# A change to a kernel

A Trainium2 kernel in raw Bass. Each change is traced through the code before it is run; then its result is given, and at the end why.

## The inputs

The reference program's inputs, by name, type and shape:

~~~text
L0_attn_emb: float32 [8, 256, 128]
L0_attn_W1: float32 [128, 128]
L0_attn_W2: float32 [128, 128]
L0_attn_W3: float32 [128, 128]
L0_attn_Wo: float32 [128, 128]
L0_ffn_Wqkv: float32 [6, 128, 3072]
L0_ffn_q_scale: float32 [6, 64]
L0_ffn_k_scale: float32 [6, 64]
L0_ffn_Wo: float32 [6, 1024, 128]
L0_ffn_ln_g: float32 [6, 128]
L0_ffn_ln_b: float32 [6, 128]
L0_ffn_W1: float32 [6, 128, 682]
L0_ffn_b1: float32 [6, 682]
L0_ffn_W2: float32 [6, 341, 128]
L0_ffn_b2: float32 [6, 128]
L0_c: float32 [8, 128]
L0_wmod: float32 [128, 768]
~~~

## The kernel

This version passes the check below. Parts that the changes do not touch are left out, as marked.

~~~python
from contextlib import ExitStack
import concourse.bass as bass
from concourse import mybir
ACT = mybir.ActivationFunctionType
ALU = mybir.AluOpType
AX = mybir.AxisListType
F32 = mybir.dt.float32
BF16 = mybir.dt.bfloat16
P = 128
B, N, E = 8, 256, 128
T = B * N
DEPTH = 6
AH, AD = 8, 16
AG = E // AD
AT = N // AH
H, D = 16, 64
INNER = H * D
W = 32
SPAN = 96
# ... lines 20 to 22 left out
ON = 66
OW = 96
HID = 341
HT = [(0, 128), (128, 128), (256, HID - 256)]
CH = 512
NC = T // CH
HP = N + 1
NEG = -1e30
CREDIT = 4
C_ID, C_MEAN, C_SUM2, C_MASK, C_ROPE, C_ROPE1 = 0, 128, 256, 384, 384 + 2 * SPAN, 384 + 2 * SPAN + 2 * 4 * D
C_END = C_ROPE1 + AG * AT
L_G, L_B, L_B2, L_BA, L_BG, L_END = 0, 1, 2, 3, 6, 9
def build(nc, xT, w1s, w2s, w3T, woT, cT, wmod, wqkv, scales, wo, params, w1, w2, consts, out):
    with ExitStack() as ctx:
        def sb(name, shape, dt=F32):
            return ctx.enter_context(nc.sbuf_tensor(name, shape, dt))
        def sem(name):
            return ctx.enter_context(nc.semaphore(name))
        cst = sb("cst", [P, C_END])
        ident = cst[:, C_ID:C_ID + P]
        mean_w = cst[:, C_MEAN:C_MEAN + P]
# ... lines 44 to 46 left out
        x1 = sb("x1", [P, T])
        h0 = sb("h0", [P, B * HP])
        h1 = sb("h1", [P, B * HP])
        mod = sb("mod", [P, 6, B])
        gate = sb("gate", [P, 2, B])
        wqkv_sb = sb("wqkv_sb", [P, 3 * INNER])
        wo_sb = sb("wo_sb", [P, INNER // P, E])
        w1_sb = sb("w1_sb", [P, 2 * HID])
        w2_sb = sb("w2_sb", [P, 3, E])
        par = sb("par", [P, L_END])
        scl = sb("scl", [P, 4, D])
        rope = sb("rope", [P, U, 4, D])
        k_t = sb("k_t", [P, U, H // 2, 2, SPAN])
        v_sb = sb("v_sb", [P, U, 2, H * VD + OW - VD])
        x_u = sb("x_u", [P, U, P])
        norm2 = sb("norm2", [P, 2 * H])
        norml = sb("norml", [P, 2 * H])
# ... lines 64 to 69 stand in the diff
            for s in shape:
                n *= s
            assert at + n <= 15 * 1024
            v = arena[:, at:at + n]
            if len(shape) == 2:
                v = v.rearrange("p (a b) -> p a b", a=shape[0])
            elif len(shape) == 3:
                v = v.rearrange("p (a b c) -> p a b c", a=shape[0], b=shape[1])
            return v
        t_cos = take(0, 2, INNER)
        t_sin = take(2048, 2, INNER)
        sq = take(4096, 2, INNER)
        q_t = take(6144, H // 2, P)
        s_sb = take(7168, 2, HC, SPAN)
# ... lines 84 to 96 stand in the diff
        a_raw = take(10240, 2, CH)
        a_w1 = take(11264, AG, 2 * AD)
        a_w2 = take(11520, AG, 2 * AD)
        a_w3 = take(11776, E)
        a_wo = take(11904, E)
        a_cT = take(12032, B)
        a_sil = take(12040, B)
        a_wm = take(12288, 6 * E)
        a_qs = sb("a_qs", [P, 2, P])
# ... lines 106 to 112 left out
        a_nmax = sb("a_nmax", [P, 8])
        a_den = sb("a_den", [P, 8])
        a_rden = sb("a_rden", [P, 8])
        ps = ctx.enter_context(nc.psum_tensor("ps", [P, 8, 512], F32))
        def pair_of_banks(g):
            return ps[:, 2 * g:2 * g + 2, :]
        names = """
        const_loaded x_loaded a_loaded mod_loaded w_a_loaded w_f_loaded w_q_loaded zeroed bf_ready
        silu_e silu_1 silu_r silu_ready mod_mm mod_ready gate_abs gate_sign
# ... lines 122 to 131 stand in the diff
        def ln_tensor(pe, src, ready, k):
            for c in range(NC):
                ready(pe, c)
# ... lines 135 to 170 stand in the diff
            sp.dma_start(cst[:, :], consts).then_inc(s["const_loaded"], 16)
            sp.dma_start(x1[:, :], xT).then_inc(s["x_loaded"], 16)
            sp.dma_start(a_cT, cT).then_inc(s["mod_loaded"], 16)
            sp.dma_start(a_wm, wmod).then_inc(s["mod_loaded"], 16)
            sp.dma_start(a_w1, w1s).then_inc(s["a_loaded"], 16)
            sp.dma_start(a_w2, w2s).then_inc(s["a_loaded"], 16)
            sp.dma_start(a_w3, w3T).then_inc(s["a_loaded"], 16)
            sp.dma_start(a_wo, woT).then_inc(s["a_loaded"], 16)
            sp.wait_ge(s["a_turned"], CREDIT + 32)
            with sp.Fori(0, DEPTH) as layer:
                sp.wait_ge(s["v_proj"], CREDIT + 16 * layer)
                sp.dma_start(wqkv_sb[:, :], wqkv[layer, :, :]).then_inc(s["w_q_loaded"], 16)
                sp.wait_ge(s["rope_ready"], CREDIT + layer)
                sp.dma_start(scl[:, :, :], scales[layer, :, :].unsqueeze(0).to_broadcast([P, 4, D]))\
                  .then_inc(s["w_q_loaded"], 16)
                sp.wait_ge(s["projected"], CREDIT + 16 * layer)
                sp.dma_start(wo_sb[:, :, :], wo[layer, :, :].rearrange("(c p) e -> p c e", p=P))\
                  .then_inc(s["w_a_loaded"], 16)
                sp.wait_ge(s["f_done"], CREDIT + NC * layer)
                sp.dma_start(w1_sb[:, :], w1[layer, :, :]).then_inc(s["w_f_loaded"], 16)
                sp.dma_start(w2_sb[:, 0:2, :], w2[layer, 0:256, :].rearrange("(c p) e -> p c e", p=P))\
# ... lines 192 to 200 stand in the diff
            pool.memset(v_sb[:, :, :, :], 1.0).then_inc(s["zeroed"], 1)
            pool.memset(k_t[:, :, :, :, :], 0.0).then_inc(s["zeroed"], 1)
            with pool.Fori(0, 2) as bb:
                with pool.Fori(0, AH) as head:
                    i = pool.snap(bb * AH + head)
                    col = pool.snap(bb * N + head * AT)
                    pool.wait_ge(s["a_scored"], CREDIT + 2 * i)
                    pool.wait_ge(s["a_k_ready"], AG)
                    for c in range(2):
                        pool.tensor_copy(a_qs[:, c, :].rearrange("p (g t) -> p g t", g=AG),
                                         a_q[:, :, bass.ds(col + 16 * c, 16)]).then_inc(s["a_staged"], 1)
                    pool.tensor_copy(a_ks[:, :].rearrange("p (g t) -> p g t", g=AG),
                                     a_k[:, :, bass.ds(col, AT)]).then_inc(s["a_staged"], 1)
# ... lines 214 to 217 left out
            pool.wait_ge(s["h0_ready"], B)
            def rotate(pair, m):
                n = 2 * pair + m
                for j in range(2):
                    pool.wait_ge(s["roped"], CREDIT + 4 * n + 2 * j + 2)
                    pool.tensor_tensor(t_cos[:, j, :], t_cos[:, j, :], t_sin[:, j, :], ALU.add)\
                        .then_inc(s["rope_added"], 1)
                pool.wait_ge(s["inverted"], CREDIT + n + 1)
                pool.wait_ge(s["rope_added"], CREDIT + 2 * n + 2)
# ... lines 227 to 247 stand in the diff
            pe.wait_ge(s["silu_ready"], 1)
            for k in range(6):
                mm = pe.matmul(ps[:, 7, B * k:B * k + B], a_wm[:, E * k:E * k + E], a_sil, start=True, stop=True)
            mm.then_inc(s["mod_mm"], 1)
            pe.wait_ge(s["mod_ready"], 1)
            pe.wait_ge(s["const_loaded"], 16)
# ... lines 254 to 256 left out
            pe.wait_ge(s["ln_scaled"], B)
            pe.wait_ge(s["a_loaded"], 64)
            for n, w in enumerate((a_w1, a_w2)):
                for g in range(AG):
# ... lines 261 to 263 left out
                    for j in range(4):
                        mm = pe.matmul(ps[32 * j:32 * j + 32, i % 4, :], w[:, g, :],
# ... lines 266 to 275 left out
            with pe.Fori(0, 2 * AH) as i:
                pe.wait_ge(s["a_staged"], 7 * i + 7)
                pe.wait_ge(s["a_v_ready"], CREDIT + 4 * i)
                for j in range(4):
                    mm = pe.matmul(ps[:, 6, P * j:P * j + P], a_hs[:, j, :, :].rearrange("p r t -> p (r t)"),
                                   a_w3, start=True, stop=True)
                mm.then_inc(s["a_v_mm"], 1)
                for half in range(2):
                    pe.wait_ge(s["a_exped"], CREDIT + 8 * i)
                    for q in range(4):
                        j, c = 2 * half + q // 2, q % 2
                        mm = pe.matmul(ps[:, 2 * half + q // 2, N * c:N * c + N],
# ... lines 288 to 290 left out
                for half in range(2):
                    pe.wait_ge(s["a_exped"], CREDIT + 8 * i + 4 * half + 4)
                    pe.wait_ge(s["a_pt_ready"], CREDIT + 2 * i + half)
                    for q in range(4):
                        for kh in range(2):
                            mm = pe.transpose(ps[:, 4 + q // 2, P * (2 * (q % 2) + kh):][:, 0:P],
# ... lines 297 to 317 left out
            def q_k(pair, m):
                n = 2 * pair + m
                pe.wait_ge(s["x_staged"], CREDIT + 2 * n + 2)
                for j, done in ((0, "q_proj"), (1, "k_proj")):
                    if j == 0:
                        pe.wait_ge(s["q_copied"], CREDIT + n)
                    else:
                        pe.wait_ge(s["k_copied"], CREDIT + 5 * pair + 3 * m)
                    for c in range(2):
                        mm = pe.matmul(ps[:, 2 * j + c, :], x_u[:, m, :],
                                       wqkv_sb[:, INNER * j + 512 * c:][:, 0:512], start=True, stop=True)
                    mm.then_inc(s[done], 1)
            def v(pair, m):
                n = 2 * pair + m
                pe.wait_ge(s["roped"], CREDIT + 4 * n + 2)
                pe.wait_ge(s["squared"], CREDIT + 2 * n + 2)
                for c in range(2):
                    mm = pe.matmul(ps[:, c, :], x_u[:, m, :], wqkv_sb[:, 2 * INNER + 512 * c:][:, 0:512],
                                   start=True, stop=True)
                mm.then_inc(s["v_proj"], 1)
# ... lines 338 to 350 left out
            def scores(pair, m):
# ... lines 352 to 354 left out
                for g in range(2):
# ... lines 356 to 359 left out
                    for c in range(2):
# ... lines 361 to 363 left out
                        for hh in range(4):
                            h = HC * g + 2 * hh + c
                            r = D * c
                            for j in range(2):
                                mm = pe.matmul(ps[64 * j:64 * j + 64, 4 + 2 * g + c, SPAN * hh:SPAN * hh + SPAN],
# ... lines 369 to 373 left out
            def turn_p(pair, m):
                n = 2 * pair + m
                for g in range(2):
                    pe.wait_ge(s["exped"], CREDIT + 2 * n + g + 1)
                    pe.wait_ge(s["centred"], CREDIT + 2 * n + g + 1)
                    for hh in range(HC):
                        mm = pe.transpose(ps[0:SPAN, 4 + 2 * g + hh // 4, P * (hh % 4):][:, 0:P],
                                          s_sb[:, g, hh, :], ident)
                    mm.then_inc(s["p_turned"], 1)
            def attend(pair, m):
                n = 2 * pair + m
                pe.wait_ge(s["v_copied"], CREDIT + 7 * pair + 3 + 4 * m)
                for g in range(2):
                    pe.wait_ge(s["p_copied"], CREDIT + 2 * n + g + 1)
                    for hh in range(HC):
                        h = HC * g + hh
                        for j in range(2):
                            mm = pe.matmul(ps[64 * j:64 * j + 64, 4 + 2 * g + hh // 4, OW * (hh % 4):][:, 0:ON],
# ... lines 392 to 395 left out
            def project(pair, m):
                n = 2 * pair + m
                pe.wait_ge(s["o_normed"], CREDIT + 2 * n + 2)
                for c in range(H // 2):
                    mm = pe.transpose(ps[:, 4 + c // 4, P * (c % 4):][:, 0:P], o_n[:, P * c:P * c + P], ident)
                mm.then_inc(s["o_turned"], 1)
            def project_out(pair, m):
                n = 2 * pair + m
                pe.wait_ge(s["o_copied"], CREDIT + n + 1)
                for c in range(H // 2):
                    mm = pe.matmul(ps[:, 6, 0:P], wo_sb[:, c, :], o_t[:, c, :], start=(c == 0),
                                   stop=(c == H // 2 - 1))
                mm.then_inc(s["projected"], 1)
            def step(pair, m, after):
                scores(pair, m)
                if after:
                    q_k(*after)
                turn_p(pair, m)
                if after:
                    v(*after)
                attend(pair, m)
                project(pair, m)
# ... lines 418 to 466 stand in the diff
            act.wait_ge(s["mod_loaded"], 32)
            act.activation(a_sil, a_cT, ACT.Exp, scale=-1.0).then_inc(s["silu_e"], 1)
            act.wait_ge(s["mod_mm"], 1)
            act.activation(mod[:, :, :].rearrange("p k b -> p (k b)"), ps[:, 7, 0:6 * B], ACT.Copy)\
               .then_inc(s["mod_ready"], 1)
            ln_scalar(act, 0)
            for g in range(AG):
                act.wait_ge(s["a_summed"], g + 1)
                act.activation(a_k[:, g, :], ps[:, 4 + g % 2, :], ACT.Copy).then_inc(s["a_k_ready"], 1)
            with act.Fori(0, 2 * AH) as i:
                act.wait_ge(s["a_v_mm"], i + 1)
                act.wait_ge(s["a_pv"], CREDIT + i)
# ... lines 479 to 483 left out
                for half in range(2):
                    act.wait_ge(s["a_negated"], 2 * i + half + 1)
                    act.wait_ge(s["a_turned"], CREDIT + 2 * i)
                    for q in range(4):
                        k = 4 * half + q
                        act.activation(a_p[:, k, :], ps[:, 2 * half + q // 2, N * (q % 2):][:, 0:N], ACT.Exp,
                                       bias=a_nmax[:, k:k + 1], scale=AH ** -0.5,
# ... lines 491 to 498 left out
            def squares(pair, m):
                n = 2 * pair + m
                act.wait_ge(s["k_proj"], CREDIT + n + 1)
                act.wait_ge(s["normed"], CREDIT + n)
                act.activation(sq[:, 1, :], pair_of_banks(1).rearrange("p a b -> p (a b)"),
                               ACT.Square).then_inc(s["squared"], 1)
                act.wait_ge(s["roped"], CREDIT + 4 * n + 2)
                act.activation(sq[:, 0, :], pair_of_banks(0).rearrange("p a b -> p (a b)"),
                               ACT.Square).then_inc(s["squared"], 1)
# ... lines 508 to 516 left out
            def copy_q_k(pair, m):
# ... lines 518 to 524 left out
                src = pair_of_banks(1).rearrange("p a (b c) -> p (a b) c", b=4)
# ... lines 526 to 531 left out
            def copy_v(pair, m):
# ... lines 533 to 546 left out
            def exps(pair, m):
                n = 2 * pair + m
                for g in range(2):
                    act.wait_ge(s["centred"], CREDIT + 2 * n + g + 1)
                    v = s_sb[:, g, :, :].rearrange("p h k -> p (h k)")
                    act.activation(v, v, ACT.Exp).then_inc(s["exped"], 1)
            def copy_p(pair, m):
                n = 2 * pair + m
                for g in range(2):
                    act.wait_ge(s["p_turned"], CREDIT + 2 * n + g + 1)
                    act.wait_ge(s["attended"], CREDIT + 2 * n)
                    act.activation(p_t[0:SPAN, HC * g:HC * g + HC, :].rearrange("p a b -> p (a b)"),
                                   pair_of_banks(2 + g)[0:SPAN].rearrange("p a b -> p (a b)"), ACT.Copy)\
                       .then_inc(s["p_copied"], 1)
            def copy_o(pair, m):
                n = 2 * pair + m
                act.wait_ge(s["o_turned"], CREDIT + n + 1)
                act.wait_ge(s["projected"], CREDIT + n)
                act.activation(o_t.rearrange("p a b -> p (a b)"),
                               pair_of_banks(2).rearrange("p a b -> p (a b)"), ACT.Copy)\
                   .then_inc(s["o_copied"], 1)
            def step(pair, m, after):
                exps(pair, m)
                if after:
                    squares(*after)
                copy_p(pair, m)
                if after:
                    copy_v(*after)
# ... lines 575 to 608 stand in the diff
                dve.sem_inc(s[name], CREDIT)
            dve.wait_ge(s["silu_e"], 1)
            dve.tensor_scalar(a_sil, a_sil, 1.0, None, ALU.add).then_inc(s["silu_1"], 1)
            dve.wait_ge(s["silu_1"], 1)
            dve.reciprocal(a_sil, a_sil).then_inc(s["silu_r"], 1)
            dve.wait_ge(s["silu_r"], 1)
            dve.tensor_tensor(a_sil, a_sil, a_cT, ALU.mult).then_inc(s["silu_ready"], 1)
            dve.wait_ge(s["const_loaded"], 16)
            dve.tensor_copy(ident_bf[:, :], ident).then_inc(s["bf_ready"], 1)
            dve.tensor_copy(mask_bf[:, :, :, :],
                            cst[:, C_MASK:C_MASK + U * SPAN].rearrange("p (m k) -> p m k", m=U)
                            .unsqueeze(2).to_broadcast([P, U, 4, SPAN])).then_inc(s["bf_ready"], 1)
# ... lines 621 to 629 left out
            dve.wait_ge(s["gate_abs"], 4)
            for n, k in enumerate((2, 5)):
                dve.scalar_tensor_tensor(gate[:, n, :], mod[:, k, :], -1.0, gate[:, n, :], ALU.add, ALU.mult)\
                   .then_inc(s["gate_sign"], 1)
            for k in (1, 4):
                dve.tensor_scalar(mod[:, k, :], mod[:, k, :], 1.0, None, ALU.add).then_inc(s["gate_sign"], 1)
# ... lines 636 to 642 stand in the diff
                                  mod[:, 0, b:b + 1], ALU.mult, ALU.add).then_inc(s["ln_scaled"], 1)
            dve.wait_ge(s["ln_scaled"], B)
            tab = cst[:, C_ROPE1:C_ROPE1 + AG * AT].rearrange("p (g t) -> p g t", g=AG)
            for n, dst in enumerate((a_q, a_k)):
                for g in range(AG):
                    i = n * AG + g
# ... lines 649 to 685 left out
                dve.sem_inc(s["ln_scaled"], 1)
# ... lines 687 to 690 left out
            def rope_products(pair, m):
# ... lines 692 to 706 left out
            def norms(pair, m):
                n = 2 * pair + m
                dve.wait_ge(s["squared"], CREDIT + 2 * n + 2)
                dve.wait_ge(s["logged"], CREDIT + n)
                dve.tensor_reduce(norm2[:, :], sq.rearrange("p a (h d) -> p (a h) d", h=H), AX.X, ALU.add)\
                   .then_inc(s["normed"], 1)
                dve.wait_ge(s["normed"], CREDIT + n + 1)
                dve.tensor_scalar(norm2[:, :], norm2[:, :], 1e-24, None, ALU.max).then_inc(s["guarded"], 1)
# ... lines 715 to 725 left out
            def normalise(pair, m, g):
# ... lines 727 to 737 left out
            def residual(pair, b, m):
                n = 2 * pair + m
                col = b * HP + (1 + P * m)
                dve.wait_ge(s["projected"], CREDIT + n + 1)
                dve.tensor_tensor(h1[:, bass.ds(col, P)], ps[:, 6, 0:P], h0[:, bass.ds(col, P)], ALU.add)\
                   .then_inc(s["att_done"], 1)
            def stage(b, m):
                col = b * HP + P * m
                dve.tensor_scalar(x_u[0:64, m, :], h0[0:64, bass.ds(col + 1, P)], 1.0, None, ALU.mult)\
                   .then_inc(s["x_staged"], 1)
                dve.tensor_scalar(x_u[64:128, m, :], h0[64:128, bass.ds(col, P)], 1.0, None, ALU.mult)\
                   .then_inc(s["x_staged"], 1)
            def scale_q(pair, m):
                n = 2 * pair + m
                dve.wait_ge(s["inverted"], CREDIT + n + 1)
                dve.wait_ge(s["rope_added"], CREDIT + 2 * n + 1)
                q = t_cos[:, 0, :].rearrange("p (h d) -> p h d", h=H)
                dve.tensor_tensor(q, q, rnorm[:, 0:H].unsqueeze(2).to_broadcast([P, H, D]), ALU.mult)\
                   .then_inc(s["q_scaled"], 1)
            def step(pair, b, m, after, ahead=None):
                centre(pair, m, 0)
                centre(pair, m, 1)
                if after:
                    rope_products(*after)
                    norms(*after)
                if ahead:
                    dve.wait_ge(s["v_proj"], CREDIT + 2 * pair + m + 1)
                    stage(b + 1, m)
                normalise(pair, m, 0)
                normalise(pair, m, 1)
# ... lines 768 to 820 stand in the diff
    c = np.zeros((P, C_END), f)
    c[:, C_ID:C_ID + P] = np.eye(P, dtype=f)
    c[:, C_MEAN:C_MEAN + P] = f(1 / 128)
    i = np.arange(P)
    c[:, C_SUM2:C_SUM2 + P] = (i[:, None] // 32 == i[None] // 32) & (i[:, None] % 16 == i[None] % 16)
    own = np.arange(SPAN)
# ... lines 827 to 836 left out
    scale = (base[None] ** power[:, None]).astype(f)
    cos, sin = np.cos(freqs), np.sin(freqs)
    for m in range(U):
        r = slice(P * m, P * m + P)
        for k, (a, x) in enumerate(((8 * cos * scale, 1), (8 * sin * scale, -1), (cos / scale, 1), (sin / scale, -1))):
            at = C_ROPE + D * (4 * m + k)
# ... lines 843 to 887 left out
~~~

## The check

Each version is built for the chip and then run in the instruction-level simulator with its race detector on. The run must end, and the outputs must be finite and agree with the reference within bounds. A version can fail by a data race, a semaphore race, a deadlock, NaN or inf, wrong values, a read of memory that it has not written, or a refusal by the build. The simulator fills memory that was never written with NaN and refuses most reads of bytes that still belong to an earlier tile.

## Change 1, to the kernel above

~~~diff
--- before.py
+++ after.py
@@ -64,6 +64,9 @@
         rnorm = sb("rnorm", [P, 2 * H])
         rmax = sb("rmax", [P, H])
         rden = sb("rden", [P, H])
+        f_x = sb("f_x", [P, 2, CH])
+        f_sq = sb("f_sq", [P, 2, CH])
+        f_xn = sb("f_xn", [P, NC, CH])
         arena = sb("arena", [P, 15 * 1024])
         def take(at, *shape):
             n = 1
@@ -84,13 +87,11 @@
         p_t = take(8704, H, P)
         o_n = take(11264, INNER)
         o_t = take(12288, H // 2, P)
-        f_x = take(0, NC, CH)
-        f_xc = take(2048, NC, CH)
-        f_sq = take(4096, NC, CH)
-        f_r = take(6144, NC, CH)
-        f_xn = take(8192, NC, CH)
-        f_g = take(10240, 3, CH)
-        f_a = take(11776, 3, CH)
+        f_g = take(7168, 3, CH)
+        f_a = take(8704, 3, CH)
+        ln_xc = take(2048, NC, CH)
+        ln_sq = take(4096, NC, CH)
+        ln_r = take(6144, NC, CH)
         a_h = take(0, T)
         a_q = take(2048, AG, T // 4)
         a_k = take(6144, AG, T // 4)
@@ -122,10 +123,11 @@
         ln_mean ln_centred ln_squared ln_var ln_log ln_rstd ln_normed ln_scaled
         a_proj a_roped a_summed a_k_ready a_staged a_v_mm a_v_ready a_scored a_maxed a_negated a_exped
         a_turned a_pt_ready a_pv a_recip a_o_ready a_out_mm x1_ready h0_ready
-        f_shifted f_up f_gated f_prod f_down f_done
+        f_lower f_upper f_mean f_centred f_squared f_var f_log f_rstd f_normed f_scaled
+        f_gate_up f_value_up f_gated f_prod f_down f_done
         rope_ready x_staged q_proj k_proj v_proj squared roped normed guarded logged inverted
-        rope_added q_scaled k_scaled q_turned k_turned q_copied k_copied v_copied v_prev_loaded
-        scored maxed centred exped p_turned pp_turned p_copied pp_copied attended recip o_normed
+        rope_added q_scaled k_scaled q_turned k_turned q_copied k_copied v_copied
+        scored maxed centred exped p_turned p_copied attended recip o_normed
         o_turned o_copied projected att_done final_done stored
         """.split()
         s = {n: sem(n) for n in names}
@@ -135,36 +137,40 @@
                 pe.matmul(ps[:, c, :], mean_w, src[:, c, :], start=True, stop=True).then_inc(s["ln_mean"], 1)
             for c in range(NC):
                 pe.wait_ge(s["ln_squared"], NC * k + c + 1)
-                pe.matmul(ps[:, 4 + c, :], mean_w, f_sq[:, c, :], start=True, stop=True).then_inc(s["ln_var"], 1)
+                pe.matmul(ps[:, 4 + c, :], mean_w, ln_sq[:, c, :], start=True, stop=True).then_inc(s["ln_var"], 1)
         def ln_vector(dve, src, k):
             for c in range(NC):
                 dve.wait_ge(s["ln_mean"], NC * k + c + 1)
-                dve.tensor_tensor(f_xc[:, c, :], src[:, c, :], ps[:, c, :], ALU.subtract)\
+                dve.tensor_tensor(ln_xc[:, c, :], src[:, c, :], ps[:, c, :], ALU.subtract)\
                    .then_inc(s["ln_centred"], 1)
             for c in range(NC):
                 dve.wait_ge(s["ln_rstd"], NC * k + c + 1)
                 dve.wait_ge(s["ln_centred"], NC * k + c + 1)
-                dve.tensor_tensor(f_xc[:, c, :], f_xc[:, c, :], f_r[:, c, :], ALU.mult)\
+                dve.tensor_tensor(ln_xc[:, c, :], ln_xc[:, c, :], ln_r[:, c, :], ALU.mult)\
                    .then_inc(s["ln_normed"], 1)
         def ln_scalar(act, k):
             for c in range(NC):
                 act.wait_ge(s["ln_centred"], NC * k + c + 1)
-                act.activation(f_sq[:, c, :], f_xc[:, c, :], ACT.Square).then_inc(s["ln_squared"], 1)
+                act.activation(ln_sq[:, c, :], ln_xc[:, c, :], ACT.Square).then_inc(s["ln_squared"], 1)
             for c in range(NC):
                 act.wait_ge(s["ln_var"], NC * k + c + 1)
-                act.activation(f_r[:, c, :], ps[:, 4 + c, :], ACT.Ln, bias=1e-5).then_inc(s["ln_log"], 1)
+                act.activation(ln_r[:, c, :], ps[:, 4 + c, :], ACT.Ln, bias=1e-5).then_inc(s["ln_log"], 1)
                 act.wait_ge(s["ln_log"], NC * k + c + 1)
-                act.activation(f_r[:, c, :], f_r[:, c, :], ACT.Exp, scale=-0.5).then_inc(s["ln_rstd"], 1)
+                act.activation(ln_r[:, c, :], ln_r[:, c, :], ACT.Exp, scale=-0.5).then_inc(s["ln_rstd"], 1)
         x1_c = x1[:, :].rearrange("p (c t) -> p c t", c=NC)
         credited = """
-        f_shifted f_up f_gated f_prod f_down f_done rope_ready x_staged q_proj k_proj v_proj squared
-        roped normed guarded logged inverted rope_added q_scaled k_scaled q_turned k_turned q_copied
-        k_copied v_copied v_prev_loaded scored maxed centred exped p_turned pp_turned p_copied pp_copied
-        attended recip o_normed o_turned o_copied projected att_done a_scored a_exped a_v_ready
-        a_pt_ready a_o_ready a_pv a_turned
+        f_lower f_upper f_mean f_centred f_squared f_var f_log f_rstd f_normed f_scaled
+        f_gate_up f_value_up f_gated f_prod f_down f_done
+        rope_ready x_staged q_proj k_proj v_proj squared roped normed guarded logged inverted
+        rope_added q_scaled k_scaled q_turned k_turned q_copied k_copied v_copied
+        scored maxed centred exped p_turned p_copied attended recip o_normed
+        o_turned o_copied projected att_done
+        a_scored a_exped a_v_ready a_pt_ready a_o_ready a_pv a_turned
         """.split()
         h0_b = h0[:, :].rearrange("p (b t) -> p b t", b=B)
         h1_b = h1[:, :].rearrange("p (b t) -> p b t", b=B)
+        def snap(engine, value):
+            return value if isinstance(value, int) else engine.snap(value)
         block = ctx.enter_context(nc.Block())
         @block.sync
         def _(sp):
@@ -192,9 +198,10 @@
                   .then_inc(s["w_f_loaded"], 16)
                 sp.dma_start(w2_sb[0:HT[2][1], 2, :], w2[layer, 256:HID, :]).then_inc(s["w_f_loaded"], 16)
                 sp.dma_start(par[:, :], params[layer, :, :]).then_inc(s["w_f_loaded"], 16)
-            sp.wait_ge(s["final_done"], B)
-            sp.dma_start(out, x1[:, :]).then_inc(s["stored"], 16)
-            sp.wait_ge(s["stored"], 16)
+            for c in range(NC):
+                sp.wait_ge(s["final_done"], 2 * c + 2)
+                sp.dma_start(out[:, CH * c:CH * c + CH], x1[:, CH * c:CH * c + CH]).then_inc(s["stored"], 16)
+            sp.wait_ge(s["stored"], 16 * NC)
         @block.gpsimd
         def _(pool):
             pool.memset(h0[:, :], 0.0).then_inc(s["zeroed"], 1)
@@ -227,21 +234,29 @@
                 k = t_cos[:, 1, :].rearrange("p (h d) -> p h d", h=H)
                 pool.tensor_tensor(k, k, rnorm[:, H:2 * H].unsqueeze(2).to_broadcast([P, H, D]), ALU.mult)\
                     .then_inc(s["k_scaled"], 1)
-            with pool.Fori(0, DEPTH) as layer:
-                first = pool.snap(layer * B)
+            def tables(layer):
                 pool.wait_ge(s["w_q_loaded"], 32 * layer + 32)
-                pool.wait_ge(s["f_done"], CREDIT + NC * layer)
+                pool.wait_ge(s["rope_added"], CREDIT + 32 * layer)
                 for m in range(U):
                     pool.tensor_tensor(rope[:, m, :, :],
                                        cst[:, C_ROPE + 4 * D * m:C_ROPE + 4 * D * (m + 1)]
                                        .rearrange("p (k d) -> p k d", k=4), scl[:, :, :], ALU.mult)
                 pool.drain().then_inc(s["rope_ready"], 1)
-                rotate(first, 0)
+            def layer_body(layer, more):
+                first = snap(pool, layer * B)
                 with pool.Fori(0, B - 1) as b:
                     pair = pool.snap(first + b)
                     rotate(pair, 1)
                     rotate(pair + 1, 0)
                 rotate(first + (B - 1), 1)
+                if more:
+                    tables(layer + 1)
+                    rotate(first + B, 0)
+            tables(0)
+            rotate(0, 0)
+            with pool.Fori(0, DEPTH - 1) as layer:
+                layer_body(layer, True)
+            layer_body(DEPTH - 1, False)
         @block.tensor
         def _(pe):
             pe.wait_ge(s["mod_loaded"], 32)
@@ -418,49 +433,103 @@
                 if after:
                     turn_q_k(*after)
                 project_out(pair, m)
-            pe.wait_ge(s["zeroed"], 3)
-            pe.wait_ge(s["bf_ready"], 2)
-            pe.wait_ge(s["h0_ready"], B)
-            with pe.Fori(0, DEPTH) as layer:
-                first = pe.snap(layer * B)
-                pe.wait_ge(s["w_q_loaded"], 32 * layer + 32)
-                pe.wait_ge(s["w_a_loaded"], 16 * layer + 16)
-                pe.wait_ge(s["f_done"], CREDIT + NC * layer)
-                q_k(first, 0)
-                v(first, 0)
-                turn_q_k(first, 0)
+            def mean(layer, c):
+                q = NC * layer + c
+                pe.wait_ge(s["f_lower"], CREDIT + q + 1)
+                pe.wait_ge(s["f_upper"], CREDIT + q + 1)
+                pe.wait_ge(s["f_centred"], CREDIT + q - 1)
+                pe.matmul(ps[:, c % 2, :], mean_w, f_x[:, c % 2, :], start=True, stop=True)\
+                  .then_inc(s["f_mean"], 1)
+            def variance(layer, c):
+                q = NC * layer + c
+                pe.wait_ge(s["f_squared"], CREDIT + q + 1)
+                pe.wait_ge(s["f_log"], CREDIT + q - 1)
+                pe.matmul(ps[:, 2 + c % 2, :], mean_w, f_sq[:, c % 2, :], start=True, stop=True)\
+                  .then_inc(s["f_var"], 1)
+            def last_step(layer, pair):
+                scores(pair, 1)
+                mean(layer, 0)
+                mean(layer, 1)
+                turn_p(pair, 1)
+                variance(layer, 0)
+                variance(layer, 1)
+                attend(pair, 1)
+                mean(layer, 2)
+                project(pair, 1)
+                variance(layer, 2)
+                project_out(pair, 1)
+            def feed_forward(layer, more):
+                first = NC * layer
+                def gate_up(c, i):
+                    at, size = HT[i]
+                    k = 3 * c + i
+                    pe.wait_ge(s["f_gated"], CREDIT + 3 * first + k - 1)
+                    pe.matmul(ps[0:size, 4 + k % 2, :], w1_sb[:, HID + at:HID + at + size], f_xn[:, c, :],
+                              start=True, stop=True).then_inc(s["f_gate_up"], 1)
+                def value_up(c, i):
+                    at, size = HT[i]
+                    pe.wait_ge(s["f_prod"], CREDIT + 3 * first + 3 * c + i)
+                    pe.matmul(ps[0:size, 6, :], w1_sb[:, at:at + size], f_xn[:, c, :],
+                              start=True, stop=True).then_inc(s["f_value_up"], 1)
+                def down(c, i):
+                    at, size = HT[i]
+                    pe.wait_ge(s["f_prod"], CREDIT + 3 * first + 3 * c + i + 1)
+                    if i == 0:
+                        pe.wait_ge(s["f_done"], CREDIT + first + c)
+                    mm = pe.matmul(ps[:, 7, :], w2_sb[0:size, i, :], f_a[0:size, i, :],
+                                   start=(i == 0), stop=(i == 2))
+                    if i == 2:
+                        mm.then_inc(s["f_down"], 1)
+                pe.wait_ge(s["w_f_loaded"], 64 * layer + 64)
+                for c in range(NC):
+                    if c == 3 and more:
+                        pe.wait_ge(s["w_q_loaded"], 32 * layer + 64)
+                        pe.wait_ge(s["w_a_loaded"], 16 * layer + 32)
+                        pe.wait_ge(s["f_centred"], CREDIT + first + NC)
+                        pe.wait_ge(s["f_log"], CREDIT + first + NC)
+                        q_k(layer * B + B, 0)
+                    pe.wait_ge(s["f_scaled"], CREDIT + first + c + 1)
+                    gate_up(c, 0)
+                    if c:
+                        down(c - 1, 2)
+                    else:
+                        pe.wait_ge(s["att_done"], CREDIT + 16 * layer + 16)
+                    value_up(c, 0)
+                    gate_up(c, 1)
+                    value_up(c, 1)
+                    down(c, 0)
+                    gate_up(c, 2)
+                    value_up(c, 2)
+                    down(c, 1)
+                    if c == 0:
+                        mean(layer, 3)
+                    if c == 1:
+                        variance(layer, 3)
+                down(NC - 1, 2)
+                if more:
+                    v(layer * B + B, 0)
+                    turn_q_k(layer * B + B, 0)
+            def layer_body(layer, more):
+                first = snap(pe, layer * B)
                 with pe.Fori(0, B - 1) as b:
                     pair = pe.snap(first + b)
                     step(pair, 0, (pair, 1))
                     step(pair, 1, (pair + 1, 0))
-                last = pe.snap(first + (B - 1))
+                last = snap(pe, first + (B - 1))
                 step(last, 0, (last, 1))
-                step(last, 1, None)
-                pe.wait_ge(s["w_f_loaded"], 64 * layer + 64)
-                pe.wait_ge(s["att_done"], CREDIT + 16 * layer + 16)
-                def shifted(pe, c):
-                    pe.wait_ge(s["f_shifted"], CREDIT + 2 * NC * layer + 2 * NC)
-                ln_tensor(pe, f_x, shifted, layer + 2)
-                for c in range(NC):
-                    n = NC * layer + c
-                    pe.wait_ge(s["ln_scaled"], n + 1 + B + B)
-                    if c == 0:
-                        pe.wait_ge(s["ln_rstd"], NC * layer + 3 * NC)
-                    if c:
-                        pe.wait_ge(s["f_gated"], CREDIT + 3 * n)
-                        pe.wait_ge(s["f_prod"], CREDIT + 3 * n)
-                    for k in range(2):
-                        for i, (at, size) in enumerate(HT):
-                            col = HID * (1 - k) + at
-                            pe.matmul(ps[0:size, 3 * (1 - k) + i, :], w1_sb[:, col:col + size], f_xn[:, c, :],
-                                      start=True, stop=True).then_inc(s["f_up"], 1)
-                    if c >= 2:
-                        pe.wait_ge(s["f_done"], CREDIT + n - 1)
-                    for i, (at, size) in enumerate(HT):
-                        pe.wait_ge(s["f_prod"], CREDIT + 3 * n + i + 1)
-                        mm = pe.matmul(ps[:, 6 + c % 2, :], w2_sb[0:size, i, :], f_a[0:size, i, :],
-                                       start=(i == 0), stop=(i == 2))
-                    mm.then_inc(s["f_down"], 1)
+                last_step(layer, last)
+                feed_forward(layer, more)
+            pe.wait_ge(s["zeroed"], 3)
+            pe.wait_ge(s["bf_ready"], 2)
+            pe.wait_ge(s["h0_ready"], B)
+            pe.wait_ge(s["w_q_loaded"], 32)
+            pe.wait_ge(s["w_a_loaded"], 16)
+            q_k(0, 0)
+            v(0, 0)
+            turn_q_k(0, 0)
+            with pe.Fori(0, DEPTH - 1) as layer:
+                layer_body(layer, True)
+            layer_body(DEPTH - 1, False)
         @block.scalar
         def _(act):
             act.preload_act_table_set("natural_log_exp_and_others")
@@ -575,34 +644,76 @@
                 copy_o(pair, m)
                 if after:
                     copy_q_k(*after)
-            act.wait_ge(s["zeroed"], 3)
-            with act.Fori(0, DEPTH) as layer:
-                act.preload_act_table_set("natural_log_exp_and_others")
-                first = act.snap(layer * B)
-                act.wait_ge(s["f_done"], CREDIT + NC * layer)
-                squares(first, 0)
-                copy_v(first, 0)
-                copy_q_k(first, 0)
+            def shift(layer, c):
+                act.wait_ge(s["att_done"], CREDIT + 16 * layer + 4 * c + 4)
+                act.wait_ge(s["f_centred"], CREDIT + NC * layer + c - 1)
+                act.activation(f_x[64:128, c % 2, :].rearrange("p (b t) -> p b t", b=2),
+                               h1_b[64:128, 2 * c:2 * c + 2, 0:N], ACT.Copy).then_inc(s["f_upper"], 1)
+            def square(layer, c):
+                q = NC * layer + c
+                act.wait_ge(s["f_centred"], CREDIT + q + 1)
+                act.wait_ge(s["f_normed"], CREDIT + q - 1)
+                act.activation(f_sq[:, c % 2, :], f_xn[:, c, :], ACT.Square).then_inc(s["f_squared"], 1)
+            def inverse_deviation(layer, c):
+                q = NC * layer + c
+                act.wait_ge(s["f_var"], CREDIT + q + 1)
+                act.activation(f_sq[:, c % 2, :], ps[:, 2 + c % 2, :], ACT.Ln, bias=1e-5).then_inc(s["f_log"], 1)
+                act.wait_ge(s["f_log"], CREDIT + q + 1)
+                act.activation(f_sq[:, c % 2, :], f_sq[:, c % 2, :], ACT.Exp, scale=-0.5)\
+                   .then_inc(s["f_rstd"], 1)
+            def last_step(layer, pair):
+                shift(layer, 0)
+                shift(layer, 1)
+                exps(pair, 1)
+                square(layer, 0)
+                square(layer, 1)
+                copy_p(pair, 1)
+                shift(layer, 2)
+                inverse_deviation(layer, 0)
+                inverse_deviation(layer, 1)
+                copy_o(pair, 1)
+                square(layer, 2)
+                inverse_deviation(layer, 2)
+                shift(layer, 3)
+            def gates(layer, c):
+                for i, (at, size) in enumerate(HT):
+                    k = 3 * c + i
+                    act.wait_ge(s["f_gate_up"], CREDIT + 3 * NC * layer + k + 1)
+                    act.wait_ge(s["f_prod"], CREDIT + 3 * NC * layer + k - 2)
+                    act.activation(f_g[0:size, i, :], ps[0:size, 4 + k % 2, :], ACT.Gelu,
+                                   bias=par[0:size, L_BG + i:L_BG + i + 1]).then_inc(s["f_gated"], 1)
+            def feed_forward(layer, more):
+                act.wait_ge(s["attended"], CREDIT + 32 * layer + 32)
+                gates(layer, 0)
+                square(layer, 3)
+                gates(layer, 1)
+                inverse_deviation(layer, 3)
+                gates(layer, 2)
+                if more:
+                    squares(layer * B + B, 0)
+                gates(layer, 3)
+                if more:
+                    copy_v(layer * B + B, 0)
+                    copy_q_k(layer * B + B, 0)
+            def layer_body(layer, more):
+                first = snap(act, layer * B)
                 with act.Fori(0, B - 1) as b:
                     pair = act.snap(first + b)
                     step(pair, 0, (pair, 1))
                     step(pair, 1, (pair + 1, 0))
-                last = act.snap(first + (B - 1))
+                last = snap(act, first + (B - 1))
                 step(last, 0, (last, 1))
-                step(last, 1, None)
-                act.wait_ge(s["att_done"], CREDIT + 16 * layer + 16)
-                act.wait_ge(s["projected"], CREDIT + 16 * layer + 16)
-                for c in range(NC):
-                    act.activation(f_x[64:128, c, :].rearrange("p (b t) -> p b t", b=2),
-                                   h1_b[64:128, 2 * c:2 * c + 2, 0:N], ACT.Copy).then_inc(s["f_shifted"], 1)
-                ln_scalar(act, layer + 2)
-                for c in range(NC):
-                    n = NC * layer + c
-                    for i, (at, size) in enumerate(HT):
-                        act.wait_ge(s["f_up"], CREDIT + 6 * n + i + 1)
-                        act.wait_ge(s["f_prod"], CREDIT + 3 * n)
-                        act.activation(f_g[0:size, i, :], ps[0:size, 3 + i, :], ACT.Gelu,
-                                       bias=par[0:size, L_BG + i:L_BG + i + 1]).then_inc(s["f_gated"], 1)
+                last_step(layer, last)
+                feed_forward(layer, more)
+            act.wait_ge(s["zeroed"], 3)
+            act.preload_act_table_set("natural_log_exp_and_others")
+            squares(0, 0)
+            copy_v(0, 0)
+            copy_q_k(0, 0)
+            with act.Fori(0, DEPTH - 1) as layer:
+                act.preload_act_table_set("natural_log_exp_and_others")
+                layer_body(layer, True)
+            layer_body(DEPTH - 1, False)
         @block.vector
         def _(dve):
             for name in credited:
@@ -636,7 +747,7 @@
             dve.wait_ge(s["gate_sign"], 6)
             dve.wait_ge(s["x_loaded"], 16)
             ln_vector(dve, x1_c, 0)
-            xc = f_xc.rearrange("p c t -> p (c t)")
+            xc = ln_xc.rearrange("p c t -> p (c t)")
             for b in range(B):
                 dve.wait_ge(s["ln_normed"], b // 2 + 1)
                 dve.tensor_scalar(a_h[:, N * b:N * b + N], xc[:, N * b:N * b + N], mod[:, 1, b:b + 1],
@@ -768,53 +879,105 @@
                 if after:
                     scale_q(*after)
                 residual(pair, b, m)
-            with dve.Fori(0, DEPTH) as layer:
-                first = dve.snap(layer * B)
-                dve.wait_ge(s["v_proj"], CREDIT + 2 * first)
-                dve.wait_ge(s["f_done"], CREDIT + NC * layer)
-                stage(0, 0)
-                stage(0, 1)
-                dve.wait_ge(s["rope_ready"], CREDIT + layer + 1)
-                rope_products(first, 0)
-                norms(first, 0)
-                scale_q(first, 0)
+            def shift(layer, c):
+                q = NC * layer + c
+                dve.wait_ge(s["att_done"], CREDIT + 16 * layer + 4 * c + 4)
+                dve.wait_ge(s["f_centred"], CREDIT + q - 1)
+                dve.tensor_copy(f_x[0:64, c % 2, :].rearrange("p (b t) -> p b t", b=2),
+                                h1_b[0:64, 2 * c:2 * c + 2, 1:HP]).then_inc(s["f_lower"], 1)
+            def subtract_mean(layer, c):
+                dve.wait_ge(s["f_mean"], CREDIT + NC * layer + c + 1)
+                dve.tensor_tensor(f_xn[:, c, :], f_x[:, c % 2, :], ps[:, c % 2, :], ALU.subtract)\
+                   .then_inc(s["f_centred"], 1)
+            def divide(layer, c):
+                q = NC * layer + c
+                dve.wait_ge(s["f_rstd"], CREDIT + q + 1)
+                dve.wait_ge(s["f_centred"], CREDIT + q + 1)
+                dve.tensor_tensor(f_xn[:, c, :], f_xn[:, c, :], f_sq[:, c % 2, :], ALU.mult)\
+                   .then_inc(s["f_normed"], 1)
+                dve.wait_ge(s["f_normed"], CREDIT + q + 1)
+                dve.tensor_scalar(f_xn[:, c, :], f_xn[:, c, :], par[:, L_G:L_G + 1], par[:, L_B:L_B + 1],
+                                  ALU.mult, ALU.add).then_inc(s["f_scaled"], 1)
+            def last_step(layer, pair):
+                shift(layer, 0)
+                shift(layer, 1)
+                centre(pair, 1, 0)
+                centre(pair, 1, 1)
+                subtract_mean(layer, 0)
+                subtract_mean(layer, 1)
+                shift(layer, 2)
+                dve.wait_ge(s["w_f_loaded"], 64 * layer + 64)
+                divide(layer, 0)
+                normalise(pair, 1, 0)
+                normalise(pair, 1, 1)
+                subtract_mean(layer, 2)
+                divide(layer, 1)
+                residual(pair, B - 1, 1)
+                shift(layer, 3)
+                divide(layer, 2)
+            def feed_forward(layer, more):
+                first = NC * layer
+                def product(c, i):
+                    size = HT[i][1]
+                    k = 3 * first + 3 * c + i
+                    dve.wait_ge(s["f_gated"], CREDIT + k + 1)
+                    dve.wait_ge(s["f_value_up"], CREDIT + k + 1)
+                    dve.wait_ge(s["f_down"], CREDIT + first + c)
+                    dve.scalar_tensor_tensor(f_a[0:size, i, :], ps[0:size, 6, :],
+                                             par[0:size, L_BA + i:L_BA + i + 1], f_g[0:size, i, :],
+                                             ALU.add, ALU.mult).then_inc(s["f_prod"], 1)
+                def add(c):
+                    dve.wait_ge(s["f_down"], CREDIT + first + c + 1)
+                    dve.scalar_tensor_tensor(h0_b[:, 2 * c:2 * c + 2, 1:HP],
+                                             ps[:, 7, :].rearrange("p (b t) -> p b t", b=2), par[:, L_B2:L_B2 + 1],
+                                             h1_b[:, 2 * c:2 * c + 2, 1:HP], ALU.add, ALU.add)\
+                       .then_inc(s["f_done"], 1)
+                dve.wait_ge(s["attended"], CREDIT + 32 * layer + 32)
+                for c in range(NC):
+                    for i in range(3):
+                        product(c, i)
+                        if c == 3 and i == 1 and more:
+                            norms(layer * B + B, 0)
+                    if c == 0:
+                        subtract_mean(layer, 3)
+                    if c == 2 and more:
+                        dve.wait_ge(s["rope_ready"], CREDIT + layer + 2)
+                        rope_products(layer * B + B, 0)
+                    add(c)
+                    if c == 0 and more:
+                        dve.wait_ge(s["f_done"], CREDIT + first + 1)
+                        dve.wait_ge(s["v_proj"], CREDIT + 16 * layer + 16)
+                        stage(0, 0)
+                        stage(0, 1)
+                    if c == 1:
+                        divide(layer, 3)
+                    if not more:
+                        dve.wait_ge(s["f_done"], CREDIT + first + c + 1)
+                        for b in (2 * c, 2 * c + 1):
+                            dve.scalar_tensor_tensor(x1[:, N * b:N * b + N], h0[:, HP * b + 1:HP * b + HP],
+                                                     gate[:, 1, b:b + 1], x1[:, N * b:N * b + N],
+                                                     ALU.mult, ALU.add).then_inc(s["final_done"], 1)
+                if more:
+                    scale_q(layer * B + B, 0)
+            def layer_body(layer, more):
+                first = snap(dve, layer * B)
                 with dve.Fori(0, B - 1) as b:
                     pair = dve.snap(first + b)
                     step(pair, b, 0, (pair, 1), ahead=True)
                     step(pair, b, 1, (pair + 1, 0), ahead=True)
-                last = dve.snap(first + (B - 1))
+                last = snap(dve, first + (B - 1))
                 step(last, B - 1, 0, (last, 1))
-                step(last, B - 1, 1, None)
-                dve.wait_ge(s["att_done"], CREDIT + 16 * layer + 16)
-                for c in range(NC):
-                    dve.tensor_copy(f_x[0:64, c, :].rearrange("p (b t) -> p b t", b=2),
-                                    h1_b[0:64, 2 * c:2 * c + 2, 1:HP]).then_inc(s["f_shifted"], 1)
-                dve.wait_ge(s["f_shifted"], CREDIT + 2 * NC * layer + 2 * NC)
-                dve.wait_ge(s["w_f_loaded"], 64 * layer + 64)
-                ln_vector(dve, f_x, layer + 2)
-                for c in range(NC):
-                    dve.wait_ge(s["ln_normed"], NC * layer + 2 * NC + c + 1)
-                    dve.tensor_scalar(f_xn[:, c, :], f_xc[:, c, :], par[:, L_G:L_G + 1], par[:, L_B:L_B + 1],
-                                      ALU.mult, ALU.add).then_inc(s["ln_scaled"], 1)
-                for c in range(NC):
-                    n = NC * layer + c
-                    for i, (at, size) in enumerate(HT):
-                        dve.wait_ge(s["f_gated"], CREDIT + 3 * n + i + 1)
-                        dve.wait_ge(s["f_up"], CREDIT + 6 * n + 3 + i + 1)
-                        dve.wait_ge(s["f_down"], CREDIT + n)
-                        dve.scalar_tensor_tensor(f_a[0:size, i, :], ps[0:size, i, :],
-                                                 par[0:size, L_BA + i:L_BA + i + 1], f_g[0:size, i, :],
-                                                 ALU.add, ALU.mult).then_inc(s["f_prod"], 1)
-                    dve.wait_ge(s["f_down"], CREDIT + n + 1)
-                    v = h1_b[:, 2 * c:2 * c + 2, 1:HP]
-                    dve.scalar_tensor_tensor(h0_b[:, 2 * c:2 * c + 2, 1:HP], ps[:, 6 + c % 2, :].rearrange("p (b t) -> p b t", b=2),
-                                             par[:, L_B2:L_B2 + 1], v, ALU.add, ALU.add)\
-                       .then_inc(s["f_done"], 1)
-            dve.wait_ge(s["f_done"], CREDIT + NC * DEPTH)
-            for b in range(B):
-                dve.scalar_tensor_tensor(x1[:, N * b:N * b + N], h0[:, HP * b + 1:HP * b + HP],
-                                         gate[:, 1, b:b + 1], x1[:, N * b:N * b + N], ALU.mult, ALU.add)\
-                   .then_inc(s["final_done"], 1)
+                last_step(layer, last)
+                feed_forward(layer, more)
+            stage(0, 0)
+            stage(0, 1)
+            dve.wait_ge(s["rope_ready"], CREDIT + 1)
+            rope_products(0, 0)
+            norms(0, 0)
+            scale_q(0, 0)
+            with dve.Fori(0, DEPTH - 1) as layer:
+                layer_body(layer, True)
+            layer_body(DEPTH - 1, False)
 def constants():
     import numpy as np
     f = np.float32
~~~

### Trace

1. Diff inventory, in order.
   - f_x, f_sq (2×512 each) and f_xn (4×512) become SBUF tensors.
   - f_g moves to arena 7168 and f_a to 8704. f_xc, f_sq and f_r become ln_xc, ln_sq and ln_r at their old addresses.
   - Twelve f_ semaphores arrive, and five names go.
   - The ln helpers take the renamed buffers, `credited` is rewritten, and `snap` is added.
   - SP stores x1 in four pieces.
   - Pool gets `tables`, with a rope_added wait in place of f_done.
   - PE, ACT and DVE get `last_step` and an interleaved `feed_forward`. Mean uses banks 0/1, variance 2/3, gate 4/5, value 6, down 7. The next layer's first unit is started inside it.
   - The last layer is peeled with an int index.

2. Arena. s_sb is 7168 to 8704 and p_t is 8704 to 10752, so f_g (7168 to 8704) lies on s_sb and f_a (8704 to 10240) on p_t. Does gates(L,0) overwrite s_sb too early? ACT has `act.wait_ge(s["attended"], CREDIT + 32 * layer + 32)`, and PE issues attend after turn_p, so s_sb has been read. DVE waits the same count before product, and attend is the reader of p_t. The next layer's t_cos, t_sin, sq and q_t end at 7168, clear of both. SBUF growth is 16 KiB, and the printed tensors leave tens of KiB, so no exact sum is needed.

3. Reuse of f_x. c=0 and c=2 share slot 0. Both shift(2) wait f_centred at CREDIT+4L+1, which is subtract 0, and that followed f_mean 0, so PE had read the slot. For c=0 of layer 1 the value is CREDIT+3, so c=2 of layer 0 is finished; c=1 gets CREDIT+4. The two halves count on separate semaphores, and mean waits both. Every element is written before mean reads it.

4. Reuse of f_sq and banks 2/3. square(2) waits f_normed CREDIT+4L+1, meaning divide 0 has read the inverse deviation. Ln overwrites the slot only after f_var. variance(2) waits f_log CREDIT+4L+1, so bank 2 has been read. Exp and the in-place multiply each wait their own predecessor. Closed.

5. Do mean 0/1 and variance 0/1 meet readers of banks 0 to 3 left by the last q and k transposes? They follow scores(pair,1), whose q_t and k_t inputs come from copy_q_k, the reader of those banks. Its waits are left out, but any correct scores needs those copies.

6. last_step order by hand.
   - DVE: shift 0,1, centre, subtract 0,1, shift 2, divide 0, normalise, subtract 2, divide 1, residual, shift 3, divide 2.
   - PE: scores, mean 0,1, turn_p, variance 0,1, attend, mean 2, project, variance 2, project_out.
   - ACT: shift 0,1, exps, square 0,1, copy_p, shift 2, inverse 0,1, copy_o, square 2, inverse 2, shift 3.

   Variance 0 needs square 0, right after exps. Attend needs copy_p, which needs turn_p. Variance 2 needs square 2, after copy_o, which needs project, issued earlier. Shift 3 needs att_done 16L+16, from residual, after project_out. No cycle.

7. Feed forward counts, first trip. gate_up k waits f_gated k-1, so a bank is rewritten only after gate k-2. gates wait f_prod k-2, so the product that read f_g three back is done. value_up waits all earlier products on bank 6. For c=0, att_done protects bank 6 from residual; banks 4/5 are covered by o_copied before project_out, and bank 7 by o_normed. down(c,0) waits f_done first+c, and product waits f_down first+c before f_a is rewritten. Distinct engines stay off one bank at once.

8. Middle trip, chunk 3's normalisation. PE mean 3 ends c=0; DVE subtract 3 follows product(0,2); ACT square 3 follows gates(0); variance 3 ends c=1; inverse 3 precedes gates(2); divide 3 follows add(1), which needs down(1,2), issued at PE c=2 where f_scaled first+3 already stands. PE c=3 then finds f_scaled first+4. No cycle.

9. Next layer's unit. Stage waits f_done first+1 (batch 0 written) and v_proj 16L+16 (x_u free). q_k at c=3 waits f_centred and f_log at first+4, so banks 0 to 3 are read out. Weight counts 32L+64 and 16L+32 match layer L+1's loads; SP needs only v_proj, rope_ready and projected for those, all met. tables(L+1) waits rope_added 32(L+1), so rope readers are done; DVE waits rope_ready L+2.

10. Could ACT squares block gates(3)? Its printed waits are k_proj, normed n and roped 4n+2. DVE issues rope_products at c=2, before add(2), so these are met. norms comes after product(3,1), which needs gates(3). If the logarithm that waits `guarded` sits in squares, ACT would wait on norms while DVE waits on f_gated: a cycle. Lines 508 to 516 and the bodies of copy_v and copy_q_k are left out, so the printed text does not place that wait. This stays open.

11. h0 batches 6 and 7: add(3) has no direct f_done wait before the next layer's stage(6) and stage(7). scale_q follows add(3) on the FIFO queue, its count reaches PE, and centre waits PE's scores. That chain orders the read. Likewise par and w1/w2 are reloaded only after f_done 4(L+1), which follows every gate and product.

12. Last trip, layer 5 with more false: add(c), then its f_done wait, then two x1 updates. SP chunk c waits final_done 2c+2 and reads only those columns. The final wait is 64, the full sum of four DMAs. The int index needs no snap.

13. Weighing. No printed line gives a race, a bank conflict or an unwritten read. The one serious doubt is the unplaced `guarded` wait of step 10; if it were in squares, a hang in layer 0 would be certain. The riskiest printed new access is q_k into banks 0 to 3 during the feed forward, closed by `pe.wait_ge(s["f_log"], CREDIT + first + NC)` with its f_centred twin. The forecast is a pass, with a hang as the main alternative.

Verdict before the run: it passes the check (chance of passing: 60 in 100).

### Result

The version passed the check.

## Why change 1 passed

A near version failed with a semaphore race:

~~~text
SemaphoreRace: PE (I-1300) waits for semaphore $144 f_shifted >= 6, which can be met by Activation (I-2710) (incremented it to 5), Activation (I-2717) (incremented it to 6) and also by DVE (I-3723) (incremented it to 7), DVE (I-3730) (incremented it to 8): on hardware the wait may pass after either.
~~~

From that version to this one (the hunks that bear on the fault; 3 others are left out):

~~~diff
--- before.py
+++ after.py
@@ -124,5 +124,5 @@
         a_proj a_roped a_summed a_k_ready a_staged a_v_mm a_v_ready a_scored a_maxed a_negated a_exped
         a_turned a_pt_ready a_pv a_recip a_o_ready a_out_mm x1_ready h0_ready
-        f_shifted f_mean f_centred f_squared f_var f_log f_rstd f_normed f_scaled
+        f_lower f_upper f_mean f_centred f_squared f_var f_log f_rstd f_normed f_scaled
         f_gate_up f_value_up f_gated f_prod f_down f_done
         rope_ready x_staged q_proj k_proj v_proj squared roped normed guarded logged inverted
@@ -160,5 +160,5 @@
         x1_c = x1[:, :].rearrange("p (c t) -> p c t", c=NC)
         credited = """
-        f_shifted f_mean f_centred f_squared f_var f_log f_rstd f_normed f_scaled
+        f_lower f_upper f_mean f_centred f_squared f_var f_log f_rstd f_normed f_scaled
         f_gate_up f_value_up f_gated f_prod f_down f_done
         rope_ready x_staged q_proj k_proj v_proj squared roped normed guarded logged inverted
@@ -436,5 +436,6 @@
             def mean(layer, c):
                 q = NC * layer + c
-                pe.wait_ge(s["f_shifted"], CREDIT + 2 * q + 2)
+                pe.wait_ge(s["f_lower"], CREDIT + q + 1)
+                pe.wait_ge(s["f_upper"], CREDIT + q + 1)
                 pe.wait_ge(s["f_centred"], CREDIT + q - 1)
                 pe.matmul(ps[:, c % 2, :], mean_w, f_x[:, c % 2, :], start=True, stop=True)\
@@ -647,5 +649,5 @@
                 act.wait_ge(s["f_centred"], CREDIT + NC * layer + c - 1)
                 act.activation(f_x[64:128, c % 2, :].rearrange("p (b t) -> p b t", b=2),
-                               h1_b[64:128, 2 * c:2 * c + 2, 0:N], ACT.Copy).then_inc(s["f_shifted"], 1)
+                               h1_b[64:128, 2 * c:2 * c + 2, 0:N], ACT.Copy).then_inc(s["f_upper"], 1)
             def square(layer, c):
                 q = NC * layer + c
@@ -883,5 +885,5 @@
                 dve.wait_ge(s["f_centred"], CREDIT + q - 1)
                 dve.tensor_copy(f_x[0:64, c % 2, :].rearrange("p (b t) -> p b t", b=2),
-                                h1_b[0:64, 2 * c:2 * c + 2, 1:HP]).then_inc(s["f_shifted"], 1)
+                                h1_b[0:64, 2 * c:2 * c + 2, 1:HP]).then_inc(s["f_lower"], 1)
             def subtract_mean(layer, c):
                 dve.wait_ge(s["f_mean"], CREDIT + NC * layer + c + 1)
~~~

It could most easily have broken at `f_x`, whose two partition halves come from different engines. ACT's `shift` writes `f_x[64:128, ...]` and DVE's `shift` writes `f_x[0:64, ...]`; `mean` reads both.

In the near version both counted on `f_shifted`, and `mean` waited `CREDIT + 2 * q + 2`. At q=0 that is 6, the wait in the message. For chunk 1 of layer 0 the `shift` waits ask only `att_done` 4+8 and `f_centred` 4+0, so either engine can issue both early shifts unaided. ACT's two counts, to 5 and 6, therefore meet the wait with DVE's half of slot 0 not yet written. The message names exactly those ACT increments and DVE's to 7 and 8. The rule is the message's: a wait that different increments can meet may pass after either.

Here `pe.wait_ge(s["f_lower"], CREDIT + q + 1)` and `pe.wait_ge(s["f_upper"], CREDIT + q + 1)` each count one writer above the initial credit. At q=0 each asks 5. Running one chunk ahead to 6 does no harm, since ScalarE and VectorE are strict FIFO (a skill page) and chunk 0 comes first. `f_centred` at `CREDIT + q - 1` holds the third shift until slot 0 has been read. A chip run: not run.

The trace in hindsight. The forecast was right. Step 3 decided it: "The two halves count on separate semaphores, and mean waits both." It did not work out what one shared count would allow, namely two ACT counts reaching 6, and step 13 ranked `q_k` into banks 0 to 3 as the riskier access.



Step 10's doubt, a `guarded` wait inside `squares` before `gates(3)`, is settled: such a wait would have hung, and the version passed. Where that wait stands remains unprinted. Step 5 rested on left-out lines ("any correct scores needs those copies"); the pass agrees with it in the simulator only.

To carry over. When two engines each write part of a double-buffered tile, check whether the reader waits on one shared count. If either engine can run a chunk ahead, its increments can stand in for the other's, so count each writer separately.
